# A change to a kernel

A Trainium2 kernel in raw Bass. Each change is traced through the code before it is run; then its result is given, and at the end why.

## The inputs

From the reference program:

~~~python
kernel_name = 'mk_gnn_resnorm_d1_gnn_r8_327bd9'
~~~

The reference program's inputs, by name, type and shape:

~~~text
x: float32 [12500, 128]
src: int32 [200000]
dst: int32 [200000]
edge_attr_128: float32 [200000, 128]
L0_gnn_ln1_w: float32 [128]
L0_gnn_lin_l_w: float32 [128, 128]
L0_gnn_lin_l_b: float32 [128]
L0_gnn_lin_r_w: float32 [128, 128]
L0_gnn_lin_r_b: float32 [128]
L0_gnn_lin_edge_w: float32 [128, 128]
L0_gnn_att: float32 [8, 16]
L0_gnn_attn_bias: float32 [128]
L0_gnn_ln2_w: float32 [128]
L0_gnn_fc_w: float32 [512, 128]
L0_gnn_proj_w: float32 [128, 512]
~~~

## The kernel

This version passes the check below. Parts that the changes do not touch are left out, as marked.

~~~python
from contextlib import ExitStack
import concourse.bass as bass
from concourse import mybir
P = 128
N, E, D, H = 12500, 200000, 128, 8
HC = D // H
CH = 14
EG = CH * P
G = -(-E // EG)
EP = G * EG
CW = CH + CH % 2
GROUPS = [(0, 4), (4, 4), (8, 3), (11, 3)]
HALVES = [(0, 8), (8, CH - 8)]
UN = 4
# ... lines 15 to 18 left out
WT = 216
HID = 4 * D
MAX_ROUNDS = -(-(G + N // P) // UN)
MS = HC + 1
AW = H * MS
BIG = 1.0e30
# ... lines 25 to 29 left out
AX = mybir.AxisListType
# ... lines 31 to 33 left out
def gnn_kernel(nc, x, ea_t, edges, dst_row, bounds, ln1_w, wlr_t, blr, we_t, att, attn_bias,
# ... lines 35 to 37 left out
    with ExitStack() as ctx:
# ... lines 39 to 46 left out
        ident = sb("ident", [P, P])
# ... lines 48 to 50 left out
        iota_p = sb("iota_p", [P, 1])
        iota_w = sb("iota_w", [P, WT])
        node_no = sb("node_no", [P, P, CW], BF16)
        w_lr = sb("w_lr", [P, 2 * D])
        b_lr = sb("b_lr", [P, 2 * D])
        w_e = sb("w_e", [P, D])
        w_fc = sb("w_fc", [P, HID])
        w_pr = sb("w_pr", [P, 4, D])
# ... lines 59 to 66 left out
        base_f = sb("base_f", [P, WT])
        delta_f = sb("delta_f", [P, WT])
        item_i = sb("item_i", [P, 2, WT], I32)
# ... lines 70 to 82 left out
        edg = sb("edg", [P, UN, 3, CW], I32)
        drow = sb("drow", [P, UN, P], I32)
        ea = sb("ea", [P, 2, EG])
        gx = sb("gx", [P, UN, CH, D])
        xrw = sb("xrw", [P, 2, 3, D], BF16)
        xw = sb("xw", [P, UN, D])
        dl = sb("dl", [P, 2, CW], BF16)
        runf = sb("runf", [P, 2, P])
        m16 = sb("m16", [P, 2, P, CW], BF16)
        m32 = sb("m32", [P, 2, CH, P])
        mt = sb("mt", [P, 2, CH * P], BF16)
        zr = sb("zr", [P, CH, D])
        zl = sb("zl", [P, CH, D])
        lg = sb("lg", [P, 2, CH * H])
        scan = sb("scan", [P, P])
        vlast = sb("vlast", [P, CH, H])
        vs = sb("vs", [P, 2, CH, 2 * H + 1], BF16)
        pen = sb("pen", [P, CH])
        cand = sb("cand", [P, CH, H])
        mblk = sb("mblk", [P, H])
        pen2 = sb("pen2", [P, 1])
        ms = sb("ms", [P, 2 * H], BF16)
        farg = sb("farg", [P, H])
        fac = sb("fac", [P, 2, H])
        dlt = sb("dlt", [P, CH * H])
        dmin = sb("dmin", [P, CH * H])
        msg = sb("msg", [P, CH * H, MS])
        accs = sb("accs", [P, 2, AW + H + 1])
        tmpa = sb("tmpa", [P, AW])
        sel = sb("sel", [P, 2, P])
        rden = sb("rden", [P, 2, H])
        attn = sb("attn", [P, D])
        xab = sb("xab", [P, D])
        x1 = sb("x1", [P, 2, D])
        y1 = sb("y1", [P, 2, D])
        st2 = sb("st2", [P, 2, 6])
        mv2 = sb("mv2", [P, 2, 2])
        ln_v = sb("ln_v", [P, 2])
        rs2 = sb("rs2", [P, 2])
        hn = sb("hn", [P, D])
        hnt = sb("hnt", [P, P])
        hid = sb("hid", [P, 4, P])
        ob = sb("ob", [P, 2, D])
        pz = ps("pz", [P, 2, 4, D])
        pmt = ps("pmt", [P, 2, 8 * P], BF16)
# ... lines 128 to 130 left out
        pnd = ps("pnd", [P, 512])
        ch_lt, ch_vt, ch_cand, ch_sh = pch[:, 0:P], pch[:, P:P + CH * H], pch[:, 248:248 + 9 * CH], pch[:, 384:384 + CH * H]
        carry, aggr = pcy[:, 0:AW + H + 1], pag[:, 0:AW]
# ... lines 134 to 157 left out
        idx_loaded = sems("idx_loaded", UN)
        ea_loaded = sems("ea_loaded", 2)
        xw_loaded = sems("xw_loaded", UN)
        gathered = sems("gathered", UN)
        stored = sem("stored")
        pe_lt = sem("pe_lt"); pe_z = sem("pe_z"); pe_mt = sem("pe_mt"); pe_carry = sem("pe_carry")
        pe_vt = sem("pe_vt"); pe_sel = sem("pe_sel"); pe_sh = sem("pe_sh"); pe_ht = sem("pe_ht")
        pe_fc = sem("pe_fc"); pe_agg = sem("pe_agg"); pe_proj = sem("pe_proj")
        a_runf = sem("a_runf"); a_mt = sem("a_mt"); a_hi = sem("a_hi"); a_relu = sem("a_relu")
        a_ln = sem("a_ln"); a_rs = sem("a_rs"); a_m32 = sem("a_m32"); a_hnt = sem("a_hnt")
        a_hid = sem("a_hid"); a_fac = sem("a_fac"); a_exp = sem("a_exp")
        v_dl = sem("v_dl"); v_last = sem("v_last"); v_diff = sem("v_diff"); v_m = sem("v_m")
        v_scan = sem("v_scan"); v_tmp = sem("v_tmp"); v_acc = sem("v_acc"); v_vlast = sem("v_vlast")
        v_low = sem("v_low"); v_leak = sem("v_leak"); v_att = sem("v_att"); v_lg = sem("v_lg")
        v_pen = sem("v_pen"); v_cand = sem("v_cand"); v_mblk = sem("v_mblk"); v_max = sem("v_max")
        v_farg = sem("v_farg"); v_mhi = sem("v_mhi"); v_mlo = sem("v_mlo"); v_dlt = sem("v_dlt")
        v_dmin = sem("v_dmin"); v_msg = sem("v_msg"); v_den = sem("v_den"); v_rden = sem("v_rden")
        v_attn = sem("v_attn"); v_xab = sem("v_xab"); v_x1 = sem("v_x1"); v_st = sem("v_st")
        v_mv = sem("v_mv"); v_hn = sem("v_hn"); v_y1 = sem("v_y1")
        v_y = sem("v_y"); v_stf = sem("v_stf"); v_mvf = sem("v_mvf")
        v_out = sem("v_out"); v_pen2 = sem("v_pen2"); v_sel = sem("v_sel")
        LOADS = 10
        PEEL = 2 * UN
        def items(eng, body, depth):
            eng.wait_ge(tables, 1)
            more = eng.value_load(more_i[0:1, 0:1], min_val=0, max_val=MAX_ROUNDS - G // UN)
            n_rounds = eng.snap(more + G // UN)
            n_items = eng.snap(n_rounds * UN)
            for w in range(PEEL):
                body(w, w % UN, w // UN, 0, min(depth, w + 1))
            with eng.Fori(PEEL // UN, n_rounds) as r:
                w0 = eng.snap(r * UN)
                for j in range(UN):
                    body(w0 + j, j, r, 0, depth)
            for j in range(depth - 1):
                body(n_items + j, j % UN, n_rounds + j // UN, j + 1, depth)
            return n_items
        def done(w, back, n=1, per=1):
            return w * per + (n - back * per)
        def in_slot(r, j, back, slots, per):
            return r * (per * UN // slots) + ((j - back) // slots + 1) * per
        def batches(eng, body, depth):
            for b in range(2 * UP):
                body(b, b // UP, b % UP, 0, min(depth, b + 1))
            with eng.Fori(2, BATCHES // UP) as t:
                b0 = eng.snap(t * UP)
                for s in range(UP):
# ... lines 205 to 210 stand in the diff
        block = ctx.enter_context(nc.Block())
        @block.sync
        def _(sp):
            sp.dma_start(bnd[:], bounds).then_inc(w_loaded, 16)
            sp.dma_start(w_lr[:], wlr_t).then_inc(w_loaded, 16)
            sp.dma_start(b_lr[:], blr.broadcast_to([P, 2 * D])).then_inc(w_loaded, 16)
            sp.dma_start(ln1[:], ln1_w).then_inc(w_loaded, 16)
            sp.dma_start(ln2[:], ln2_w).then_inc(w_loaded, 16)
            sp.dma_start(w_e[:], we_t).then_inc(w_loaded, 16)
            sp.dma_start(w_fc[:], fc_t).then_inc(w_loaded, 16)
            sp.dma_start(w_pr[:], proj_t).then_inc(w_loaded, 16)
            sp.dma_start(att_b[:], att.broadcast_to([P, D])).then_inc(w_loaded, 16)
            sp.dma_start(a_bias[:], attn_bias.broadcast_to([P, D])).then_inc(w_loaded, 16)
# ... lines 224 to 226 left out
            def p_step(b, t, s, lo, hi):
                if lo <= 0 < hi:
                    if not (isinstance(b, int) and b < UP):
                        sp.wait_ge(p_hn, b - (UP - 1))
                        alone(sp, sp_passed)
                    sp.dma_start(px[:, s], xb[bass.ds(t, 1), s].rearrange("a p j d -> (a p) j d")).then_inc(px_loaded[s], 16)
                if lo <= 3 < hi:
                    sp.wait_ge(p_add, b - 2)
                    alone(sp, sp_passed)
                    sp.dma_start(xlb[bass.ds(t - 1, 1), s].rearrange("a p j d -> (a p) j d"),
# ... lines 237 to 239 left out
                    sp.dma_start(xrb[bass.ds(t - 1, 1), s].rearrange("a p j k d -> (a p) j k d"),
# ... lines 241 to 244 left out
            def step(w, j, r, lo, hi):
                if lo <= 0 < hi:
                    if not (isinstance(w, int) and w < UN):
                        sp.wait_ge(v_last, done(w, UN))
                        alone(sp, sp_passed)
                        sp.wait_ge(v_diff, done(w, UN))
                        alone(sp, sp_passed)
                        sp.wait_ge(v_dl, done(w, UN))
                        alone(sp, sp_passed)
                        sp.wait_ge(pe_z, done(w, UN, 4, 4))
                        alone(sp, sp_passed)
                    g = sp.value_load(item_i[0:1, 0, bass.ds(w, 1)], min_val=0, max_val=G - 1)
                    sp.dma_start(edg[:, j], edges[:, bass.ds(g, 1)].rearrange("p a k c -> p (a k) c")).then_inc(idx_loaded[j], 16)
                    sp.dma_start(drow[0:CH * H, j, :], dst_row[bass.ds(g, 1)].rearrange("a c e -> (a c) e")).then_inc(idx_loaded[j], 16)
                if lo <= 1 < hi:
                    s = (j - 1) % 2
                    if not (isinstance(w, int) and w < 3):
                        sp.wait_ge(pe_z, done(w, 3, 4, 4))
                        alone(sp, sp_passed)
                    g = sp.value_load(item_i[0:1, 0, bass.ds(w - 1, 1)], min_val=0, max_val=G - 1)
                    base = sp.value_load(item_i[0:1, 1, bass.ds(w - 1, 1)], min_val=0, max_val=N)
                    sp.dma_start(ea[:, s], ea_t[:, bass.ds(g, 1), :].rearrange("p a e -> p (a e)")).then_inc(ea_loaded[s], 16)
                    sp.dma_start(xrw[:, s], xr_tab[bass.ds(base, P)]).then_inc(ea_loaded[s], 16)
                if lo <= 3 < hi:
                    s = (j - 3) % UN
                    if not (isinstance(w, int) and w < UN + 3):
                        sp.wait_ge(v_y1, done(w, UN + 3))
# ... lines 272 to 286 stand in the diff
        def _(pool):
            nc.gpsimd.memset(ones[:], 1.0).then_inc(consts, 1)
            nc.gpsimd.iota(iota_w[:], pattern=[[1, WT]], base=0, channel_multiplier=0,
                           allow_small_or_imprecise_dtypes=True).then_inc(consts, 1)
            nc.gpsimd.iota(iota_p[:], pattern=[[0, 1]], base=0, channel_multiplier=1,
                           allow_small_or_imprecise_dtypes=True).then_inc(consts, 1)
            nc.gpsimd.iota(node_no[:], pattern=[[1, P], [0, CW]], base=0, channel_multiplier=0,
                           allow_small_or_imprecise_dtypes=True).then_inc(consts, 1)
            pool.wait_ge(consts, 4)
            nc.gpsimd.affine_select(out=tri[:], in_=ones[:], compare_op=ALU.is_ge, fill=0.0, base=0,
                                    pattern=[[1, P]], channel_multiplier=-1).then_inc(consts, 1)
            nc.gpsimd.affine_select(out=ident[:], in_=ones[:], compare_op=ALU.is_equal, fill=0.0, base=0,
                                    pattern=[[1, P]], channel_multiplier=-1).then_inc(consts, 1)
            def p_step(b, t, s, lo, hi):
                if lo <= 2 < hi:
                    k = (s - 2) % UP
                    pool.wait_ge(p_hi, b - 1)
                    nc.gpsimd.tensor_tensor(pres[:, k], pf[:, k, :, D:2 * D], pxr[:, k, :, 0], ALU.subtract).then_inc(p_res, 1)
                    pool.wait_ge(p_mid, b - 1)
                    nc.gpsimd.tensor_tensor(pxr[:, k, :, 2], pres[:, k], pxr[:, k, :, 1], ALU.subtract).then_inc(p_low, 1)
# ... lines 307 to 309 left out
            def gathers(w, j, r):
                pool.wait_ge(idx_loaded[j], in_slot(r, j, 0, UN, 32))
                if not (isinstance(w, int) and w < UN):
                    pool.wait_ge(v_msg, done(w, UN))
                alone(pool, pool_passed)
                for c in range(CH):
                    pool.indirect_dma_start(
                        out=gx[:, j, c, :], out_offset=None, in_=xl_tab,
                        in_offset=bass.IndirectOffsetOnAxis(ap=edg[:, j, 0, c:c + 1], axis=0),
                    ).then_inc(gathered[j], 16)
            items(pool, lambda w, j, r, lo, hi: gathers(w, j, r), 1)
        @block.tensor
        def _(pe):
# ... lines 323 to 328 left out
            pe.matmul(pnd[:, 0:WT], ones[:], tabs[:, 2, :], start=True, stop=True).then_inc(tab_ps, 1)
# ... lines 330 to 333 left out
            def p_step(b, t, s, lo, hi):
                if lo <= 1 < hi:
                    k = (s - 1) % UP
                    pe.wait_ge(p_hn, b)
                    if not (isinstance(b, int) and b < UP + 1):
                        pe.wait_ge(p_ht, b - UP)
                    for n in range(NB):
                        ins = pe.transpose(p_bank[k][:, n * P:(n + 1) * P], phn[:, k, n], ident[:])
                    ins.then_inc(p_tr, 1)
                    pe.wait_ge(p_ht, b)
                    if not (isinstance(b, int) and b < 2):
                        pe.wait_ge(p_add, b - 1)
                    for n in range(NB):
                        ins = pe.matmul(pz_rows[:, n], pht[:, k, n * P:(n + 1) * P], w_lr[:],
                                        start=n % 2 == 0, stop=n % 2 == 1 or n == NB - 1)
                    ins.then_inc(p_mm, 1)
# ... lines 350 to 395 stand in the diff
                    for k in range(CH):
# ... lines 397 to 424 stand in the diff
                            ins = pe.matmul(o, mt[:, v, k * P:(k + 1) * P], ms[:, part * H:(part + 1) * H],
# ... lines 426 to 449 stand in the diff
            act.wait_ge(tables, 1)
            def p_step(b, t, s, lo, hi):
                if lo <= 0 < hi:
                    act.wait_ge(p_stats, NB * b + NB)
                    if not (isinstance(b, int) and b < UP):
                        act.wait_ge(p_hn, b - (UP - 1))
                    nc.scalar.activation(plv[:, s], pmv[:, s, :, 1], ACT.Ln, bias=eps_t[:]).then_inc(p_ln, 1)
                    act.wait_ge(p_ln, b + 1)
                    nc.scalar.activation(prs[:, s], plv[:, s], ACT.Exp, scale=-0.5).then_inc(p_rstd, 1)
                if lo <= 1 < hi:
                    k = (s - 1) % UP
                    act.wait_ge(p_tr, b)
                    if not (isinstance(b, int) and b < UP + 1):
                        act.wait_ge(p_mm, b - UP)
                    nc.scalar.activation(pht[:, k], p_bank[k][:, 0:NB * P], ACT.Copy).then_inc(p_ht, 1)
                if lo <= 2 < hi:
                    k = (s - 2) % UP
                    act.wait_ge(p_add, b - 1)
                    if not (isinstance(b, int) and b < UP + 2):
                        act.wait_ge(p_stored[k], (t + (s - 2) // UP) * 32)
                    nc.scalar.activation(pxr[:, k, :, 0], pf[:, k, :, D:2 * D], ACT.Copy).then_inc(p_hi, 1)
                    act.wait_ge(p_res, b - 1)
                    nc.scalar.activation(pxr[:, k, :, 1], pres[:, k], ACT.Copy).then_inc(p_mid, 1)
# ... lines 473 to 481 stand in the diff
                nc.scalar.activation(ln_v[:, k:k + 1], mv2[:, k, 1:2], ACT.Ln, bias=eps_t[:]).then_inc(a_ln, 1)
# ... lines 483 to 531 stand in the diff
            dve.wait_ge(w_loaded, 16 * LOADS)
            dve.wait_ge(consts, 6)
            t = [0]
            def link(ins):
                t[0] += 1
                ins.then_inc(scaled_t, 1)
                dve.wait_ge(scaled_t, t[0])
            link(V.tensor_tensor(bnd_d[:], bnd[:, 1:2], bnd[:, 0:1], ALU.subtract))
            link(V.tensor_scalar(bnd_d[:], bnd_d[:], 7, None, ALU.arith_shift_right))
            V.tensor_scalar(bnd_f[:, 0:1], bnd_d[:], 1.0, None, ALU.add).then_inc(ptab, 1)
            dve.wait_ge(tab_ps, 1)
            link(V.tensor_copy(bnd_f[:, 1:2], pch[:, 0:1]))
            link(V.tensor_tensor(bnd_f[:, 2:3], bnd_f[:, 1:2], bnd_f[:, 0:1], ALU.subtract))
            link(V.tensor_copy(bnd_f[:, 3:4], bnd[:, 0:1]))
            link(V.scalar_tensor_tensor(bnd_f[:, 4:5], bnd_f[:, 2:3], -float(P), bnd_f[:, 3:4], ALU.mult, ALU.add))
            link(V.tensor_scalar(tabs[:, 3, :], iota_w[:], bnd_f[:, 2:3], None, ALU.is_ge))
            link(V.scalar_tensor_tensor(tabs[:, 1, :], iota_w[:], bnd_f[:, 1:2], tabs[:, 3, :], ALU.is_lt, ALU.mult))
            link(V.tensor_scalar(tabs[:, 3, :], iota_w[:], float(P), bnd_f[:, 4:5], ALU.mult, ALU.add))
            link(V.tensor_tensor(tabs[:, 0, :], tabs[:, 3, :], tabs[:, 1, :], ALU.mult))
            V.tensor_scalar(tabs[:, 2, :], iota_w[:], bnd_f[:, 1:2], None, ALU.is_ge).then_inc(ptab, 1)
            dve.wait_ge(tab_ps, 4)
            link(V.tensor_scalar(tabs[:, 3, :], pag[:, 0:WT], -float(N), float(N), ALU.mult, ALU.add))
            link(V.tensor_tensor(base_f[:], tabs[:, 3, :], pch[:, 0:WT], ALU.add))
            link(V.tensor_scalar(item_i[:, 0, :], pnd[:, 0:WT], float(G - 1), None, ALU.min))
            link(V.tensor_copy(item_i[:, 1, :], base_f[:]))
            link(V.memset(delta_f[:], 0.0))
            V.tensor_tensor(delta_f[:, 0:WT - 1], base_f[:, 1:WT], base_f[:, 0:WT - 1], ALU.subtract).then_inc(ptab, 1)
            dve.wait_ge(tab_ps, 5)
            link(V.tensor_copy(bnd_f[:, 5:6], pch[:, 0:1]))
            link(V.tensor_scalar(cnt_f[:, 0, :], iota_w[:, 0:P], float(UN), bnd_f[:, 5:6], ALU.mult, ALU.is_lt))
            link(V.tensor_reduce(bnd_f[:, 6:7], cnt_f[:, 0, :], AX.X, ALU.add))
            link(V.tensor_scalar(more_i[:], bnd_f[:, 6:7], float(-(G // UN)), None, ALU.add))
            V.tensor_scalar(w_lr[:], w_lr[:], ln1[:], None, ALU.mult).then_inc(scaled, 1)
            V.tensor_scalar(w_fc[:], w_fc[:], ln2[:], None, ALU.mult).then_inc(scaled, 1)
            V.tensor_copy(ident16[:], ident[:]).then_inc(scaled, 1)
# ... lines 567 to 569 left out
            link(V.memset(accs[:, :, AW + H:AW + H + 1], 1.0))
            link(V.memset(runf[:], 0.0))
            link(V.memset(vs[:], 0.0))
            V.memset(eps_t[:], EPS).then_inc(tables, 1)
            dve.wait_ge(tables, 1)
            def p_step(b, t, s, lo, hi):
                if lo <= 0 < hi:
                    dve.wait_ge(px_loaded[s], 16 * t + 16)
                    for n in range(NB):
                        ins = V.bn_stats(pst[:, s, n], px[:, s, n])
                    ins.then_inc(p_bn, 1)
                if lo <= 1 < hi:
                    k = (s - 1) % UP
                    dve.wait_ge(p_rstd, b)
                    if not (isinstance(b, int) and b < UP + 1):
                        dve.wait_ge(p_tr, b - UP)
                    for n in range(NB):
                        ins = V.tensor_scalar(phn[:, k, n], px[:, k, n], pmv[:, k, n, 0:1], prs[:, k, n:n + 1],
                                              ALU.subtract, ALU.mult)
                    ins.then_inc(p_hn, 1)
                if lo <= 0 < hi:
# ... lines 591 to 594 left out
                if lo <= 2 < hi:
                    k = (s - 2) % UP
                    if not (isinstance(b, int) and b < UP + 2):
                        dve.wait_ge(p_stored[k], (t + (s - 2) // UP) * 32)
                    dve.wait_ge(p_mm, b - 1)
                    V.tensor_tensor(pf[:, k], pz_rows[:, 0:NB], b_lr[:].unsqueeze(1).broadcast_to([P, NB, 2 * D]),
                                    ALU.add).then_inc(p_add, 1)
# ... lines 602 to 758 stand in the diff
    import numpy as np
    import concourse.bacc as bacc
    from concourse.bass_utils import run_bass_kernel_spmd
    a = lambda v: np.asarray(v)
    xs = np.zeros((NP, D), np.float32)
    xs[:N] = a(x)
# ... lines 765 to 768 left out
    edges = np.full((P, G, 3, CW), -1, np.int32)
# ... lines 770 to 780 left out
    bounds[G - 1, 1] = N - 1
# ... lines 782 to 805 left out
~~~

## The check

Each version is built for the chip and then run in the instruction-level simulator with its race detector on. The run must end, and the outputs must be finite and agree with the reference within bounds. A version can fail by a data race, a semaphore race, a deadlock, NaN or inf, wrong values, a read of memory that it has not written, or a refusal by the build. The simulator fills memory that was never written with NaN and refuses most reads of bytes that still belong to an earlier tile.

## Change 1, to the kernel above

~~~diff
--- before.py
+++ after.py
@@ -205,6 +205,8 @@
                     body(b0 + s, t, s, 0, depth)
             for s in range(depth - 1):
                 body(BATCHES + s, BATCHES // UP, s, s + 1, depth)
+        def group(w, q):
+            return w * 4 + (q - 3)
         sp_passed, pool_passed, dve_passed = sem("sp_passed"), sem("pool_passed"), sem("dve_passed")
         def alone(eng, passed):
             eng.sem_inc(passed, 1)
@@ -272,15 +274,15 @@
                         alone(sp, sp_passed)
                     base = sp.value_load(item_i[0:1, 1, bass.ds(w - 3, 1)], min_val=0, max_val=N)
                     sp.dma_start(xw[:, s], x[bass.ds(base, P), :]).then_inc(xw_loaded[s], 16)
-                if lo <= 5 < hi:
-                    base = sp.value_load(item_i[0:1, 1, bass.ds(w - 5, 1)], min_val=0, max_val=N)
-                    sp.wait_ge(v_out, done(w, 5))
+                if lo <= 6 < hi:
+                    base = sp.value_load(item_i[0:1, 1, bass.ds(w - 6, 1)], min_val=0, max_val=N)
+                    sp.wait_ge(v_out, done(w, 6))
                     alone(sp, sp_passed)
-                    if not (isinstance(w, int) and w == 5):
-                        sp.wait_ge(stored, ((w - 5)) * 16)
+                    if not (isinstance(w, int) and w == 6):
+                        sp.wait_ge(stored, (w - 6) * 16)
                         alone(sp, sp_passed)
-                    sp.dma_start(out[bass.ds(base, P), :], ob[:, (j - 5) % 2]).then_inc(stored, 16)
-            n_items = items(sp, step, 6)
+                    sp.dma_start(out[bass.ds(base, P), :], ob[:, (j - 6) % 2]).then_inc(stored, 16)
+            n_items = items(sp, step, 7)
             sp.wait_ge(stored, n_items * 16)
             alone(sp, sp_passed)
         @block.gpsimd
@@ -350,46 +352,78 @@
             batches(pe, p_step, 2)
             def z_start(w, j, q):
                 c0, n = GROUPS[q]
-                if isinstance(w, int) and w == 0 and q < 2:
+                if isinstance(w, int) and w == 1 and q < 2:
                     pe.wait_ge(p_add, BATCHES)
                 else:
-                    pe.wait_ge(v_leak, w * 4 + (q - 1))
+                    pe.wait_ge(v_leak, group(w, q - 2))
                 for k in range(n):
-                    pe.matmul(pz[:, q % 2, k], ea[:, j % 2, (c0 + k) * P:(c0 + k + 1) * P], w_e[:], start=k == 0, stop=False)
-                    pe.matmul(pz[:, q % 2, k], ident[:], gx[:, j, c0 + k], start=False, stop=False)
+                    pe.matmul(pz[:, q % 2, k], ea[:, (j - 1) % 2, (c0 + k) * P:(c0 + k + 1) * P], w_e[:], start=k == 0, stop=False)
+                    pe.matmul(pz[:, q % 2, k], ident[:], gx[:, (j - 1) % UN, c0 + k], start=False, stop=False)
             def z_end(w, j, q):
                 c0, n = GROUPS[q]
                 for k in range(n):
                     for part in range(3):
-                        ins = pe.matmul(pz[:, q % 2, k], mt[:, j % 2, (c0 + k) * P:(c0 + k + 1) * P], xrw[:, j % 2, part],
-                                        start=False, stop=k == n - 1 and part == 2)
+                        ins = pe.matmul(pz[:, q % 2, k], mt[:, (j - 1) % 2, (c0 + k) * P:(c0 + k + 1) * P],
+                                        xrw[:, (j - 1) % 2, part], start=False, stop=k == n - 1 and part == 2)
                 ins.then_inc(pe_z, 1)
-            def sums(w, u, first, last):
+            def sums(u, first, last):
                 for k in range(first, last):
                     ins = pe.matmul(aggr, m32[:, u, k], msg[:, k * H:(k + 1) * H].rearrange("p a b -> p (a b)"),
                                     start=k == 0, stop=k == CH - 1)
                 if last == CH:
                     ins.then_inc(pe_agg, 1)
             def step(w, j, r, lo, hi):
-                a, b, c = lo <= 0 < hi, lo <= 1 < hi, lo <= 2 < hi
-                v, u = (j - 1) % 2, (j - 2) % 2
-                if c:
-                    pe.wait_ge(v_msg, done(w, 2))
-                    pe.wait_ge(a_m32, done(w, 2))
-                    sums(w, u, 0, CH // 2)
-                if b:
-                    pe.wait_ge(v_lg, done(w, 1, 2, 2))
+                p, a, b, c, d = (lo <= k < hi for k in range(5))
+                v, u = (j - 2) % 2, (j - 3) % 2
+                if a:
+                    pe.wait_ge(ea_loaded[(j - 1) % 2], in_slot(r, j, 1, 2, 32))
+                    pe.wait_ge(gathered[(j - 1) % UN], in_slot(r, j, 1, UN, 16 * CH))
+                    z_start(w, j, 0)
+                    pe.wait_ge(a_mt, done(w, 1, 2, 2))
+                    z_end(w, j, 0)
+                if b:
+                    pe.wait_ge(v_lg, done(w, 2, 2, 2))
                     pe.transpose(ch_lt[0:CH * H], lg[:, v, :], ident[:]).then_inc(pe_lt, 1)
                 if c:
-                    sums(w, u, CH // 2, CH)
-                if a:
-                    pe.wait_ge(ea_loaded[j % 2], in_slot(r, j, 0, 2, 32))
-                    pe.wait_ge(gathered[j], in_slot(r, j, 0, UN, 16 * CH))
-                    z_start(w, j, 0)
-                if b:
-                    pe.wait_ge(v_scan, done(w, 1))
+                    pe.wait_ge(v_msg, done(w, 3))
+                    pe.wait_ge(a_m32, done(w, 3))
+                    sums(u, 0, CH // 2)
+                if d:
+                    pe.wait_ge(a_hid, done(w, 4))
+                    for k in range(4):
+                        ins = pe.matmul(pnd[:, 0:D], hid[:, k], w_pr[:, k], start=k == 0, stop=k == 3)
+                    ins.then_inc(pe_proj, 1)
+                if b:
+                    pe.wait_ge(v_scan, done(w, 2))
                     pe.transpose(ch_vt, scan[0:CH * H, :], ident[0:CH * H, 0:CH * H]).then_inc(pe_vt, 1)
                 if a:
+                    z_start(w, j, 1)
+                    z_end(w, j, 1)
+                if c:
+                    sums(u, CH // 2, CH)
+                if a:
+                    z_start(w, j, 2)
+                    z_end(w, j, 2)
+                if b:
+                    pe.wait_ge(v_low, done(w, 2))
+                    pe.wait_ge(a_hi, done(w, 2))
+                    for k in range(CH):
+                        o = ch_cand[:, 9 * k:9 * k + 9]
+                        pe.matmul(o, m16[:, v, :, k], vs[:, v, k, 0:9], start=True, stop=False, skip_group_check=True)
+                        ins = pe.matmul(o[:, 0:H], m16[:, v, :, k], vs[:, v, k, 9:17], start=False, stop=True,
+                                        skip_group_check=True)
+                    ins.then_inc(pe_sel, 1)
+                    if c:
+                        pe.wait_ge(v_acc, done(w, 3))
+                        pe.wait_ge(v_sel, done(w, 3))
+                    pe.matmul(carry, sel[:, u], accs[:, u], start=True, stop=True).then_inc(pe_carry, 1)
+                if a:
+                    z_start(w, j, 3)
+                    z_end(w, j, 3)
+                if c:
+                    pe.wait_ge(v_hn, done(w, 3))
+                    pe.transpose(pnd[:, 0:P], hn[:], ident[:]).then_inc(pe_ht, 1)
+                if p:
                     pe.wait_ge(v_m, done(w, 0))
                     if not (isinstance(w, int) and w < 1):
                         pe.wait_ge(a_mt, done(w, 1, 2, 2))
@@ -397,28 +431,8 @@
                         ins = pe.transpose(pmt[:, k // 8, (k % 8) * P:(k % 8 + 1) * P], m16[:, j % 2, :, k], ident16[:])
                         if k in (7, CH - 1):
                             ins.then_inc(pe_mt, 1)
-                    z_start(w, j, 1)
-                    pe.wait_ge(a_mt, done(w, 0, 2, 2))
-                    z_end(w, j, 0)
-                    z_end(w, j, 1)
-                if b:
-                    pe.wait_ge(v_low, done(w, 1))
-                    pe.wait_ge(a_hi, done(w, 1))
-                    for k in range(CH):
-                        o = ch_cand[:, 9 * k:9 * k + 9]
-                        pe.matmul(o, m16[:, v, :, k], vs[:, v, k, 0:9], start=True, stop=False, skip_group_check=True)
-                        ins = pe.matmul(o[:, 0:H], m16[:, v, :, k], vs[:, v, k, 9:17], start=False, stop=True,
-                                        skip_group_check=True)
-                    ins.then_inc(pe_sel, 1)
-                    if c:
-                        pe.wait_ge(v_acc, done(w, 2))
-                        pe.wait_ge(v_sel, done(w, 2))
-                    pe.matmul(carry, sel[:, u], accs[:, u], start=True, stop=True).then_inc(pe_carry, 1)
-                if a:
-                    z_start(w, j, 2)
-                    z_end(w, j, 2)
-                if b:
-                    pe.wait_ge(v_mlo, done(w, 1))
+                if b:
+                    pe.wait_ge(v_mlo, done(w, 2))
                     for k in range(CH):
                         o = ch_sh[:, H * k:H * k + H]
                         for part in range(2):
@@ -426,24 +440,12 @@
                                             start=part == 0, stop=part == 1, skip_group_check=True)
                     ins.then_inc(pe_sh, 1)
                 if c:
-                    pe.wait_ge(v_hn, done(w, 2))
-                    pe.transpose(pnd[:, 0:P], hn[:], ident[:]).then_inc(pe_ht, 1)
-                if a:
-                    z_start(w, j, 3)
-                if c:
-                    pe.wait_ge(a_hnt, done(w, 2))
+                    pe.wait_ge(a_hnt, done(w, 3))
                     for k in range(4):
                         ins = pe.matmul(pnd[:, k * P:(k + 1) * P], w_fc[:, k * P:(k + 1) * P], hnt[:],
                                         start=k == 0, stop=k == 3)
                     ins.then_inc(pe_fc, 1)
-                if a:
-                    z_end(w, j, 3)
-                if c:
-                    pe.wait_ge(a_hid, done(w, 2))
-                    for k in range(4):
-                        ins = pe.matmul(pnd[:, 0:D], hid[:, k], w_pr[:, k], start=k == 0, stop=k == 3)
-                    ins.then_inc(pe_proj, 1)
-            items(pe, step, 3)
+            items(pe, step, 5)
         @block.scalar
         def _(act):
             nc.scalar.preload_act_table_set("natural_log_exp_and_others")
@@ -473,9 +475,9 @@
             batches(act, p_step, 3)
             def relu(w, q):
                 c0, n = GROUPS[q]
-                if not (isinstance(w, int) and w < 1):
-                    act.wait_ge(v_leak, w * 4 + (q - 3))
-                act.wait_ge(pe_z, w * 4 + (q + 1))
+                if not (isinstance(w, int) and w < 2):
+                    act.wait_ge(v_leak, group(w, q - 4))
+                act.wait_ge(pe_z, group(w, q))
                 nc.scalar.activation(zr[:, c0:c0 + n], pz[:, q % 2, 0:n], ACT.Relu).then_inc(a_relu, 1)
             def rstd(k, ready, got_ln, got):
                 act.wait_ge(*ready)
@@ -483,49 +485,51 @@
                 act.wait_ge(a_ln, got_ln)
                 nc.scalar.activation(rs2[:, k:k + 1], ln_v[:, k:k + 1], ACT.Exp, scale=-0.5).then_inc(a_rs, 1)
             def step(w, j, r, lo, hi):
-                a, b, c, d = (lo <= k < hi for k in range(4))
-                i, v = j % 2, (j - 1) % 2
-                if a:
+                p, a, b, c, d = (lo <= k < hi for k in range(5))
+                n, i, v = j % 2, (j - 1) % 2, (j - 2) % 2
+                if a:
+                    relu(w, 0)
+                if b:
+                    act.wait_ge(v_vlast, done(w, 2))
+                    nc.scalar.activation(vs[:, v, :, 0:H], vlast[:], ACT.Copy).then_inc(a_hi, 1)
+                if d:
+                    at = done(w, 4, 2, 2)
+                    rstd(1, (v_mvf, done(w, 4)), at, at)
+                if a:
+                    relu(w, 1)
+                    act.wait_ge(v_m, done(w, 1))
+                    if c:
+                        act.wait_ge(pe_agg, done(w, 3))
+                    nc.scalar.activation(m32[:, i], m16[:, i].rearrange("p n c -> p c n")[:, 0:CH], ACT.Copy).then_inc(a_m32, 1)
+                    relu(w, 2)
+                if c:
+                    at = done(w, 3, 1, 2)
+                    rstd(0, (v_mv, done(w, 3)), at, at)
+                if c:
+                    act.wait_ge(pe_ht, done(w, 3))
+                    nc.scalar.activation(hnt[:], pnd[:, 0:P], ACT.Copy).then_inc(a_hnt, 1)
+                if a:
+                    relu(w, 3)
+                if p:
                     act.wait_ge(v_diff, done(w, 0))
-                    nc.scalar.activation(runf[0:CH * H, i], runf[0:CH * H, i], ACT.Copy, scale=BIG).then_inc(a_runf, 1)
-                if b:
-                    act.wait_ge(v_vlast, done(w, 1))
-                    nc.scalar.activation(vs[:, v, :, 0:H], vlast[:], ACT.Copy).then_inc(a_hi, 1)
-                if a:
-                    for k, (c0, n) in enumerate(HALVES):
+                    nc.scalar.activation(runf[0:CH * H, n], runf[0:CH * H, n], ACT.Copy, scale=BIG).then_inc(a_runf, 1)
+                if b:
+                    act.wait_ge(v_farg, done(w, 2))
+                    nc.scalar.activation(fac[:, v], farg[:], ACT.Exp).then_inc(a_fac, 1)
+                if p:
+                    for k, (c0, m) in enumerate(HALVES):
                         act.wait_ge(pe_mt, w * 2 + (k + 1))
-                        nc.scalar.activation(mt[:, i, c0 * P:(c0 + n) * P], pmt[:, k, 0:n * P],
+                        nc.scalar.activation(mt[:, n, c0 * P:(c0 + m) * P], pmt[:, k, 0:m * P],
                                              ACT.Copy).then_inc(a_mt, 1)
-                    relu(w, 0)
-                    act.wait_ge(v_m, done(w, 0))
-                    nc.scalar.activation(m32[:, i], m16[:, i].rearrange("p n c -> p c n")[:, 0:CH], ACT.Copy).then_inc(a_m32, 1)
-                if d:
-                    n = done(w, 3, 2, 2)
-                    rstd(1, (v_mvf, done(w, 3)), n, n)
-                if a:
-                    relu(w, 1)
-                if c:
-                    n = done(w, 2, 1, 2)
-                    rstd(0, (v_mv, done(w, 2)), n, n)
-                if a:
-                    relu(w, 2)
-                if c:
-                    act.wait_ge(pe_ht, done(w, 2))
-                    nc.scalar.activation(hnt[:], pnd[:, 0:P], ACT.Copy).then_inc(a_hnt, 1)
-                if b:
-                    act.wait_ge(v_farg, done(w, 1))
-                    nc.scalar.activation(fac[:, v], farg[:], ACT.Exp).then_inc(a_fac, 1)
-                if c:
-                    act.wait_ge(pe_fc, done(w, 2))
+                if b:
+                    act.wait_ge(v_dmin, done(w, 2))
+                    if c:
+                        act.wait_ge(pe_agg, done(w, 3))
+                    nc.scalar.activation(msg[:, :, HC], dmin[:], ACT.Exp).then_inc(a_exp, 1)
+                if c:
+                    act.wait_ge(pe_fc, done(w, 3))
                     nc.scalar.activation(hid[:].rearrange("p a n -> p (a n)"), pnd[:], ACT.Relu).then_inc(a_hid, 1)
-                if a:
-                    relu(w, 3)
-                if b:
-                    act.wait_ge(v_dmin, done(w, 1))
-                    if not (isinstance(w, int) and w < 2):
-                        act.wait_ge(pe_agg, done(w, 2))
-                    nc.scalar.activation(msg[:, :, HC], dmin[:], ACT.Exp).then_inc(a_exp, 1)
-            items(act, step, 4)
+            items(act, step, 5)
         @block.vector
         def _(dve):
             V = nc.vector
@@ -602,157 +606,154 @@
             batches(dve, p_step, 3)
             def leaky(w, q):
                 c0, n = GROUPS[q]
-                dve.wait_ge(a_relu, w * 4 + (q + 1))
+                dve.wait_ge(a_relu, group(w, q))
                 V.scalar_tensor_tensor(zl[:, c0:c0 + n], pz[:, q % 2, 0:n], SLOPE / (1.0 - SLOPE), zr[:, c0:c0 + n],
                                        ALU.mult, ALU.add).then_inc(v_leak, 1)
             def times_att(w, q):
                 c0, n = GROUPS[q]
-                dve.wait_ge(v_leak, w * 4 + (q + 1))
+                dve.wait_ge(v_leak, group(w, q))
                 V.tensor_tensor(zl[:, c0:c0 + n], zl[:, c0:c0 + n], att_b[:].unsqueeze(1).broadcast_to([P, n, D]),
                                 ALU.mult).then_inc(v_att, 1)
             def logits(w, j, half):
                 c0, n = HALVES[half]
-                dve.wait_ge(v_att, w * 4 + (2 * half + 2))
-                V.tensor_reduce(lg[:, j % 2, c0 * H:(c0 + n) * H], zl[:, c0:c0 + n].rearrange("p c (h k) -> p (c h) k", k=HC),
-                                AX.X, ALU.add).then_inc(v_lg, 1)
+                dve.wait_ge(v_att, group(w, 2 * half + 1))
+                V.tensor_reduce(lg[:, (j - 1) % 2, c0 * H:(c0 + n) * H],
+                                zl[:, c0:c0 + n].rearrange("p c (h k) -> p (c h) k", k=HC), AX.X, ALU.add).then_inc(v_lg, 1)
             def step(w, j, r, lo, hi):
-                a, b, c, d = (lo <= k < hi for k in range(4))
-                i, v, u, y = j % 2, (j - 1) % 2, (j - 2) % 2, (j - 3) % 2
-                xu = (j - 2) % UN
-                if a:
-                    dve.wait_ge(idx_loaded[j], in_slot(r, j, 0, UN, 32))
-                    V.tensor_scalar(dl[:, i], edg[:, j, 1], base_f[:, bass.ds(w, 1)], None, ALU.subtract).then_inc(v_dl, 1)
-                    if not (isinstance(w, int) and w < 2):
-                        dve.wait_ge(pe_sel, done(w, 2))
-                    V.tensor_tensor(vs[:, i, :, H], edg[:, j, 1, 0:CH], edg[:, j, 2, 0:CH], ALU.not_equal).then_inc(v_last, 1)
-                    V.tensor_tensor(runf[0:CH * H, i, 1:P], drow[0:CH * H, j, 0:P - 1], drow[0:CH * H, j, 1:P],
-                                    ALU.subtract).then_inc(v_diff, 1)
-                    dve.wait_ge(v_dl, done(w, 0))
-                    V.tensor_tensor(m16[:, i], dl[:, i].unsqueeze(1).broadcast_to([P, P, CW]), node_no[:],
-                                    ALU.is_equal).then_inc(v_m, 1)
-                if b:
-                    dve.wait_ge(pe_lt, done(w, 1))
-                    dve.wait_ge(a_runf, done(w, 1))
+                p, a, b, c, d = (lo <= k < hi for k in range(5))
+                n, v, u, y = j % 2, (j - 2) % 2, (j - 3) % 2, (j - 4) % 2
+                xu = (j - 3) % UN
+                if b:
+                    dve.wait_ge(pe_lt, done(w, 2))
+                    dve.wait_ge(a_runf, done(w, 2))
                     V.tensor_tensor_scan(scan[0:CH * H, :], runf[0:CH * H, v], ch_lt[0:CH * H], -BIG,
                                          ALU.add, ALU.max).then_inc(v_scan, 1)
-                if c:
-                    dve.wait_ge(xw_loaded[xu], in_slot(r, j, 2, UN, 16))
+                if a:
+                    leaky(w, 0)
+                if c:
+                    dve.wait_ge(xw_loaded[xu], in_slot(r, j, 3, UN, 16))
                     V.tensor_tensor(xab[:], xw[:, xu], a_bias[:], ALU.add).then_inc(v_xab, 1)
-                    V.tensor_scalar(sel[:, u, 0:1], iota_p[:], delta_f[:, bass.ds(w - 2, 1)], None,
+                if a:
+                    times_att(w, 0)
+                if c:
+                    V.tensor_scalar(sel[:, u, 0:1], iota_p[:], delta_f[:, bass.ds(w - 3, 1)], None,
                                     ALU.is_equal).then_inc(v_sel, 1)
                 if d:
-                    dve.wait_ge(v_y1, done(w, 3))
-                    dve.wait_ge(pe_proj, done(w, 3))
+                    dve.wait_ge(v_y1, done(w, 4))
+                    dve.wait_ge(pe_proj, done(w, 4))
                     V.tensor_tensor(y1[:, y], y1[:, y], pnd[:, 0:D], ALU.add).then_inc(v_y, 1)
                 if b:
-                    dve.wait_ge(pe_vt, done(w, 1))
+                    dve.wait_ge(pe_vt, done(w, 2))
                     V.tensor_tensor(vlast[:], ch_vt.rearrange("p (c h) -> p c h", h=H),
                                     vs[:, v, :, H:H + 1].broadcast_to([P, CH, H]), ALU.mult).then_inc(v_vlast, 1)
                 if d:
-                    dve.wait_ge(v_y, done(w, 3))
+                    dve.wait_ge(v_y, done(w, 4))
                     V.bn_stats(st2[:, 1], y1[:, y]).then_inc(v_stf, 1)
-                if c:
-                    dve.wait_ge(pe_agg, done(w, 2))
-                    dve.wait_ge(v_tmp, done(w, 2))
-                    V.tensor_tensor(accs[:, u, 0:AW], tmpa[:], aggr, ALU.add).then_inc(v_acc, 1)
-                if d:
-                    dve.wait_ge(v_stf, done(w, 3))
+                    dve.wait_ge(v_stf, done(w, 4))
                     alone(dve, dve_passed)
                     V.bn_aggr(mv2[:, 1], st2[:, 1]).then_inc(v_mvf, 1)
-                if c:
-                    dve.wait_ge(v_acc, done(w, 2))
+                if b:
+                    dve.wait_ge(a_hi, done(w, 2))
+                    V.tensor_tensor(vs[:, v, :, H + 1:2 * H + 1], vlast[:], vs[:, v, :, 0:H], ALU.subtract).then_inc(v_low, 1)
+                if a:
+                    leaky(w, 1)
+                    times_att(w, 1)
+                if c:
+                    dve.wait_ge(pe_agg, done(w, 3))
+                    dve.wait_ge(v_tmp, done(w, 3))
+                    V.tensor_tensor(accs[:, u, 0:AW], tmpa[:], aggr, ALU.add).then_inc(v_acc, 1)
+                if a:
+                    logits(w, j, 0)
+                if c:
+                    dve.wait_ge(v_acc, done(w, 3))
                     V.tensor_scalar(rden[:, 0], accs[:, u, HC:AW:MS], 1e-30, None, ALU.max).then_inc(v_den, 1)
-                if b:
-                    dve.wait_ge(a_hi, done(w, 1))
-                    V.tensor_tensor(vs[:, v, :, H + 1:2 * H + 1], vlast[:], vs[:, v, :, 0:H], ALU.subtract).then_inc(v_low, 1)
-                if c:
-                    dve.wait_ge(v_den, done(w, 2))
+                if d:
+                    dve.wait_ge(a_rs, done(w, 4, 2, 2))
+                    if not (isinstance(w, int) and w < 6):
+                        dve.wait_ge(stored, (w - 5) * 16)
+                    V.tensor_scalar(ob[:, y], y1[:, y], mv2[:, 1, 0:1], rs2[:, 1:2], ALU.subtract, ALU.mult).then_inc(v_out, 1)
+                if c:
+                    dve.wait_ge(v_den, done(w, 3))
                     V.reciprocal(rden[:, 1], rden[:, 0]).then_inc(v_rden, 1)
-                if a:
-                    leaky(w, 0)
-                if c:
-                    dve.wait_ge(v_rden, done(w, 2))
+                    dve.wait_ge(v_rden, done(w, 3))
                     V.tensor_tensor(attn[:].rearrange("p (h k) -> p h k", k=HC),
                                     accs[:, u, 0:AW].rearrange("p (h k) -> p h k", k=MS)[:, :, 0:HC],
                                     rden[:, 1].unsqueeze(2).broadcast_to([P, H, HC]), ALU.mult).then_inc(v_attn, 1)
-                if a:
-                    times_att(w, 0)
-                if c:
-                    dve.wait_ge(v_attn, done(w, 2))
-                    V.tensor_tensor(x1[:, u], attn[:], xab[:], ALU.add).then_inc(v_x1, 1)
-                if a:
-                    leaky(w, 1)
-                if c:
-                    dve.wait_ge(v_x1, done(w, 2))
-                    V.bn_stats(st2[:, 0], x1[:, u]).then_inc(v_st, 1)
-                if b:
-                    dve.wait_ge(pe_sel, done(w, 1))
+                if b:
+                    dve.wait_ge(pe_sel, done(w, 2))
                     V.tensor_scalar(pen[:], ch_cand.rearrange("p (c k) -> p c k", k=9)[:, :, 8], -1.0, BIG,
                                     ALU.add, ALU.mult).then_inc(v_pen, 1)
                 if c:
-                    dve.wait_ge(v_st, done(w, 2))
+                    dve.wait_ge(v_attn, done(w, 3))
+                    V.tensor_tensor(x1[:, u], attn[:], xab[:], ALU.add).then_inc(v_x1, 1)
+                if b:
+                    dve.wait_ge(v_pen, done(w, 2))
+                    V.tensor_tensor(cand[:], ch_cand.rearrange("p (c k) -> p c k", k=9)[:, :, 0:8],
+                                    pen[:].unsqueeze(2).broadcast_to([P, CH, H]), ALU.add).then_inc(v_cand, 1)
+                if c:
+                    dve.wait_ge(v_x1, done(w, 3))
+                    V.bn_stats(st2[:, 0], x1[:, u]).then_inc(v_st, 1)
+                if b:
+                    dve.wait_ge(pe_carry, done(w, 2))
+                    V.tensor_scalar(pen2[:], carry[:, AW + H:AW + H + 1], -1.0, BIG, ALU.add, ALU.mult).then_inc(v_pen2, 1)
+                    dve.wait_ge(v_cand, done(w, 2))
+                    V.tensor_reduce(mblk[:], cand[:].rearrange("p c h -> p h c"), AX.X, ALU.max).then_inc(v_mblk, 1)
+                if c:
+                    dve.wait_ge(v_st, done(w, 3))
                     alone(dve, dve_passed)
                     V.bn_aggr(mv2[:, 0], st2[:, 0]).then_inc(v_mv, 1)
-                if b:
-                    dve.wait_ge(v_pen, done(w, 1))
-                    V.tensor_tensor(cand[:], ch_cand.rearrange("p (c k) -> p c k", k=9)[:, :, 0:8],
-                                    pen[:].unsqueeze(2).broadcast_to([P, CH, H]), ALU.add).then_inc(v_cand, 1)
-                    dve.wait_ge(pe_carry, done(w, 1))
-                    V.tensor_scalar(pen2[:], carry[:, AW + H:AW + H + 1], -1.0, BIG, ALU.add, ALU.mult).then_inc(v_pen2, 1)
-                    dve.wait_ge(v_cand, done(w, 1))
-                    V.tensor_reduce(mblk[:], cand[:].rearrange("p c h -> p h c"), AX.X, ALU.max).then_inc(v_mblk, 1)
-                if a:
-                    times_att(w, 1)
-                if b:
-                    dve.wait_ge(v_mblk, done(w, 1))
-                    dve.wait_ge(v_pen2, done(w, 1))
+                if a:
+                    leaky(w, 2)
+                if b:
+                    dve.wait_ge(v_mblk, done(w, 2))
+                    dve.wait_ge(v_pen2, done(w, 2))
                     V.scalar_tensor_tensor(accs[:, v, AW:AW + H], carry[:, AW:AW + H], pen2[:], mblk[:],
                                            ALU.add, ALU.max).then_inc(v_max, 1)
-                if d:
-                    dve.wait_ge(a_rs, done(w, 3, 2, 2))
-                    if not (isinstance(w, int) and w < 5):
-                        dve.wait_ge(stored, (w - 4) * 16)
-                    V.tensor_scalar(ob[:, y], y1[:, y], mv2[:, 1, 0:1], rs2[:, 1:2], ALU.subtract, ALU.mult).then_inc(v_out, 1)
-                if b:
-                    dve.wait_ge(v_max, done(w, 1))
+                if a:
+                    times_att(w, 2)
+                if b:
+                    dve.wait_ge(v_max, done(w, 2))
                     V.tensor_copy(ms[:, 0:H], accs[:, v, AW:AW + H]).then_inc(v_mhi, 1)
                     V.scalar_tensor_tensor(farg[:], carry[:, AW:AW + H], pen2[:], accs[:, v, AW:AW + H],
                                            ALU.add, ALU.subtract).then_inc(v_farg, 1)
                 if c:
-                    dve.wait_ge(a_rs, done(w, 2, 1, 2))
+                    dve.wait_ge(a_rs, done(w, 3, 1, 2))
                     V.tensor_scalar(hn[:], x1[:, u], mv2[:, 0, 0:1], rs2[:, 0:1], ALU.subtract, ALU.mult).then_inc(v_hn, 1)
                 if b:
-                    dve.wait_ge(v_mhi, done(w, 1))
+                    dve.wait_ge(v_mhi, done(w, 2))
                     V.tensor_tensor(ms[:, H:2 * H], accs[:, v, AW:AW + H], ms[:, 0:H], ALU.subtract).then_inc(v_mlo, 1)
                 if c:
                     V.tensor_tensor(y1[:, u], x1[:, u], xw[:, xu], ALU.add).then_inc(v_y1, 1)
-                if a:
-                    leaky(w, 2)
-                if b:
-                    dve.wait_ge(pe_sh, done(w, 1))
+                if p:
+                    dve.wait_ge(idx_loaded[j], in_slot(r, j, 0, UN, 32))
+                    V.tensor_scalar(dl[:, n], edg[:, j, 1], base_f[:, bass.ds(w, 1)], None, ALU.subtract).then_inc(v_dl, 1)
+                    V.tensor_tensor(vs[:, n, :, H], edg[:, j, 1, 0:CH], edg[:, j, 2, 0:CH], ALU.not_equal).then_inc(v_last, 1)
+                    V.tensor_tensor(runf[0:CH * H, n, 1:P], drow[0:CH * H, j, 0:P - 1], drow[0:CH * H, j, 1:P],
+                                    ALU.subtract).then_inc(v_diff, 1)
+                    dve.wait_ge(v_dl, done(w, 0))
+                    V.tensor_tensor(m16[:, n], dl[:, n].unsqueeze(1).broadcast_to([P, P, CW]), node_no[:],
+                                    ALU.is_equal).then_inc(v_m, 1)
+                if a:
+                    leaky(w, 3)
+                if b:
+                    dve.wait_ge(pe_sh, done(w, 2))
                     V.tensor_tensor(dlt[:], lg[:, v], ch_sh, ALU.subtract).then_inc(v_dlt, 1)
                 if a:
-                    times_att(w, 2)
-                if b:
-                    dve.wait_ge(v_dlt, done(w, 1))
+                    times_att(w, 3)
+                if b:
+                    dve.wait_ge(v_dlt, done(w, 2))
                     V.tensor_scalar(dmin[:], dlt[:], 0.0, None, ALU.min).then_inc(v_dmin, 1)
-                if a:
-                    logits(w, j, 0)
-                if b:
-                    dve.wait_ge(a_fac, done(w, 1))
+                    dve.wait_ge(a_fac, done(w, 2))
                     V.tensor_tensor(tmpa[:].rearrange("p (h k) -> p h k", k=MS),
                                     carry[:, 0:AW].rearrange("p (h k) -> p h k", k=MS),
                                     fac[:, v].unsqueeze(2).broadcast_to([P, H, MS]), ALU.mult).then_inc(v_tmp, 1)
                 if a:
-                    leaky(w, 3)
-                if b:
-                    dve.wait_ge(a_exp, done(w, 1))
-                    V.tensor_tensor(msg[:, :, 0:HC], gx[:, (j - 1) % UN].rearrange("p c (h k) -> p (c h) k", k=HC),
+                    logits(w, j, 1)
+                if b:
+                    dve.wait_ge(a_exp, done(w, 2))
+                    V.tensor_tensor(msg[:, :, 0:HC], gx[:, (j - 2) % UN].rearrange("p c (h k) -> p (c h) k", k=HC),
                                     msg[:, :, HC:MS].broadcast_to([P, CH * H, HC]), ALU.mult).then_inc(v_msg, 1)
-                if a:
-                    times_att(w, 3)
-                    logits(w, j, 1)
-            items(dve, step, 4)
+            items(dve, step, 5)
 def kernel(x, src, dst, edge_attr_128, L0_gnn_ln1_w, L0_gnn_lin_l_w, L0_gnn_lin_l_b, L0_gnn_lin_r_w,
            L0_gnn_lin_r_b, L0_gnn_lin_edge_w, L0_gnn_att, L0_gnn_attn_bias, L0_gnn_ln2_w, L0_gnn_fc_w,
            L0_gnn_proj_w):
~~~

### Trace

1. The hunks, in order.
   - `group(w, q)` is new: it gives `4w + q - 3`, a count for `pe_z`, `a_relu`, `v_leak` and `v_att`.
   - SP: the output store moves from lag 5 to lag 6, using `v_out`, `stored` and `ob[:, (j - 6) % 2]`. Depth becomes 7.
   - PE: stage p (mask transposes, lag 0) is split from a (z, lag 1); b, c and d move to lags 2, 3 and 4. Buffers touched include `pz`, `pmt`, `pch`, `pcy`, `pag`, `pnd`, `mt`, `m16`, `gx`, `ea` and `xrw`.
   - ACT: the same five stages. `runf` and `mt` are in p, `relu` and `m32` in a, `vs`, `fac` and `msg` in b, `hnt` and `hid` in c, and the second `rstd` in d.
   - DVE: the same stages. `dl`, `vs[..H]`, `runf` and `m16` move to p, late in the body. Depth is 5.

2. `group` counts. For item w-1 and group q, the increments through that group are 4(w-1)+q+1 = 4w+q-3, which matches. The first z is w=1: q=0,1 wait on `p_add`, and q=2 waits `v_leak` >= group(1,0) = 1. At w=2, q=0 gives group(2,-2) = 3, so group 2 of item 0 has left bank 0. `relu` at w=2, q=0 waits group(2,-4) = 1, so the old `zr` group has been read. These close.

3. Slot waits for item w-1. `in_slot(r, j, 1, 2, 32)` is 64r + ((j-1)//2+1)*32. At j=0 it is 64r (item 4r-1 is the 2r-th odd item); at j=1 it is 64r+32. `gathered` at j=0 is 224r and at j=1 is 224r+224. Both match. SP refills `ea` for item w-1 after `pe_z` >= 4(w-2), so item w-3 has been consumed.

4. Stores. `v_out` >= done(w,6) = w-5 covers item w-6. The DVE `ob` write for item w-4 waits `stored` >= (w-5)*16, which frees slot w-6; at w=6 that is 16. SP step 6 needs only DVE step 4, so there is no cycle. PEEL is 8 against depth 7, so the prologue fits.

5. `rstd` counts. ACT does d before c in a step. At step w after d: w-3 first-kind plus w-3 second-kind give 2w-6, and done(w,4,2,2) = 2w-6. After c the count is 2w-5 = done(w,3,1,2). At w=3 that is 1. These close.

6. Can the new order deadlock? Take a middle step.
   - PE z0 needs `a_mt` of item w-1, from ACT step w-1. `pe_lt` then lets DVE scan.
   - `relu(w,0)` leads to `leaky(w,0)`, and `pe_vt` leads to `vlast`.
   - `a_hi` follows, and `v_low` waits on it.
   - PE has passed z1 before `pe_agg`, which DVE's `v_acc` needs.
   - `v_mv` precedes `leaky(w, 2)`, and ACT's `rstd(0)` follows `relu(w, 2)`, which needs only `leaky(w, 0)`.
   - `v_hn` precedes `v_m`, as PE wants them.
   - `hid` of item w-4 was made at ACT step w-1, so `pe_proj` is ready.
   
   No cycle is found.

7. Two-slot buffers now span items w and w-2 in one step, since n = j%2 equals v = (j-2)%2. Each needs a wait.
   - `runf[:, n]`: the DVE rewrite in p comes after the scan of item w-2. Is the scan complete? PE's `pe_vt` waits `v_scan`, and DVE waits `pe_vt` done(w,2) before p. Closed.
   - `vs[:, n, :, H]`: its reader in `pe_sel` is waited for by `dve.wait_ge(pe_sel, done(w, 2))` earlier in the step. Closed.
   - `m16[:, n]`: the `pe_sel` matmuls of item w-2 are covered by that same wait. The ACT read into `m32` for item w-2 ran at ACT step w-1 before `relu(w-1, 2)`, whose `a_relu` DVE awaited in `leaky`; the Trainium skill gives ScalarE as a strict FIFO. Closed.

8. `mt[:, n]` is the remaining one. Writer at ACT step w, stage p: `act.wait_ge(pe_mt, w * 2 + (k + 1))`, then `activation(mt[:, n, c0 * P:(c0 + m) * P], ...)`. Readers of item w-2 in that slot are `z_end` at PE step w-1 and, at PE step w stage b, `pe.matmul(o, mt[:, v, k * P:(k + 1) * P], ms[...])`. Does anything make ACT wait for that second reader?

   With w=2, j=2: n=0 and v=0, so it is the same bytes. PE's order is: stage p transposes item 2, incrementing `pe_mt` to 5 after k=7 and to 6 after k=13; only then `pe.wait_ge(v_mlo, done(w, 2))` and the 28 matmuls reading `mt[:, 0]` for item 0, ending in `pe_sh`. ACT may copy half 0 at `pe_mt` >= 5, before PE has issued any of those matmuls.

9. ACT's other waits before that copy, at w=2: `v_leak` and `pe_z` in each `relu`, `v_vlast`, `v_m` of item 1, `v_diff`, and `v_farg` of item 0. None follows `pe_sh` of item 0. The first wait that does is `v_dmin` done(w,2), reached through `pe_sh`, `v_dlt` and `v_dmin`, and it stands after the `mt` loop. `pe_sh` increments only after the reads, so no earlier semaphore could cover them. In the old code ACT wrote slot j%2 while PE's `pe_sh` read (j-1)%2, the other slot; the extra lag joins the two.

   The reverse order does not hold either: `pe_sh` waits `v_mlo`, not the new `a_mt`. So write and read of `mt[:, 0]` are unordered both ways.

10. How close are they in time? `v_mlo` comes before `v_m` in DVE's stream, so PE runs from the transposes straight into `pe_sh`, while ACT can start half 0 during transposes 8 to 13. The accesses fall together. The wrong mask would also spoil values: the shift gathered for item 0 would use item 2's one-hot rows.

11. Remaining places.
    - `m32[:, i]` is rewritten after `pe_agg` done(w,3). Closed.
    - `msg[:, :, HC]` has the same wait. Closed.
    - `pnd`: DVE's `v_y` precedes `v_hn`, which gates `pe_ht`. Closed.
    - `ms` is rewritten after DVE has waited on the previous `pe_sh`. Closed.
    - `lg[:, (j - 1) % 2]`: the old slot's `dlt` ran a step earlier on DVE, and its `pe_lt` was awaited by the scan. Closed.
    - `gx[:, (j - 2) % UN]` is protected by Pool's `v_msg` done(w,UN). Closed.

12. Weighing. One fault stands: ACT's overwrite of `mt` for item w against PE's `pe_sh` reads for item w-2, first at w=2 and in every later step holding both stages. It is present on every schedule, since no semaphore chain joins the pair. Wrong values would be a consequence, met later than the detector's report. The forecast is a data race on `mt` in SBUF.

Verdict before the run: it fails with a data race (chance of passing: 4 in 100).

### Result

The version failed with a data race.

~~~text
RaceCondition: Single-core race (core 0)
WRITE(mt) without proper synchronization with prior op READ(mt) which is PE instruction #418, but this WRITE is only synchronized with PE instructions through #410.
Prior Instruction I-2444 :  PE Matmult out=[dt.float32@pch_set+384:[[512, 128], [1, 8]]] in=[dt.bfloat16@ms_set+8:[[16, 128], [1, 8]], dt.bfloat16@mt_set:[[3584, 128], [1, 128]]] start_tensor_calc=False stop_tensor_calc=True tile_size=(128, 128) tile_position=(0, 0) 
Current Instruction I-4776 : ACT Activation wait:S[pe_mt]>=5 out=[dt.bfloat16@mt_set:[[3584, 128], [1, 1024]]] in=[dt.bfloat16@pmt_set:[[2048, 128], [1, 1024]], 0, 1, 0] func=ActivationFunctionType.Copy  update:S[a_mt]++1
~~~

## Trying a fix

Steps 8 and 9 found it: PE's READ(mt) #418 (I-2444) is a pe_sh matmul, while ACT's WRITE(mt) I-4776 waits pe_mt>=5, covering PE only through #410. The write needs pe_sh from item w-2, counted w-1.

~~~diff
--- before.py
+++ after.py
@@ -518,4 +518,6 @@
                     nc.scalar.activation(fac[:, v], farg[:], ACT.Exp).then_inc(a_fac, 1)
                 if p:
+                    if b:
+                        act.wait_ge(pe_sh, done(w, 2))
                     for k, (c0, m) in enumerate(HALVES):
                         act.wait_ge(pe_mt, w * 2 + (k + 1))
~~~

At w=2 the wait asks for pe_sh>=1, after item 0's last mt read; both halves then follow it. PE reaches pe_sh after this step's transposes and v_mlo, needing only a_mt from earlier items, so no cycle appears. The b guard drops the wait for w=0 and w=1, and z_end's older reads are covered by pe_z. A recount of the other paired slots finds no like gap; a hidden second fault remains the main risk. Chance of passing: 87 in 100.

The patched version passed the check.

The run confirms that the added `act.wait_ge(pe_sh, done(w, 2))` removes the race without a deadlock, and no second fault showed; the patched version was not run on a chip. The patch cures the fault. It keeps both `mt` copies off the `pe_sh` matmuls of item w-2, which is the fault itself, and it gives up one overlap: the copy of half 0 may no longer run beside the transposes of k=8 to 13, which stand before those matmuls. The copy of half 1 waited for all the transposes already. The five-stage split stays. A third `mt` slot would be another mend, not run.

## Why change 1 failed

A semaphore count raised by a matmul or transpose covers the matmuls and transposes that stand before its increment in PE's stream, and none after it: the Trainium skill says that matmuls complete in program order, and `pe_mt` vouches for nothing issued after its transpose. Before the change, PE's `pe_sh` reads for item w-2 preceded item w's transposes, so the copy's own `pe_mt` wait covered them. A chip could be harmed too, since no semaphore orders the pair and item 2's mask can replace item 0's.

The trace in hindsight. Step 8 decided it, and step 9 showed that no earlier ACT wait follows `pe_sh`.

Step 1 is false in "b, c and d move to lags 2, 3 and 4": on PE the old a, b and c were lags 0, 1 and 2, and d is a new stage holding the projection.

Step 8 names the full 28-matmul block; the message names one of them, the second matmul of the k=0 pair.

The passing run of the patched version bears out the no-deadlock claim of step 6 with the added ACT wait in place, and the closures of steps 2 to 5, 7 and 11 as far as the simulator checks. Step 10's overlap in time and wrong values were not tested by any run.

To carry over. When a pipeline change adds lag between filling a buffer slot and its last read, or moves that read within the reader's stream, check that some wait before the refill is met only after that read. The wait may be on a semaphore that the reader increments after the read, or on one that follows it through other engines.
